# A change to a kernel

A Trainium2 kernel in raw Bass for eight cores. Each change is traced through the code before it is run; then its result is given, and at the end why.

## The inputs

The reference program's inputs, by name, type and shape, before any split over the cores:

~~~text
L0_attn_hidden_states: float32 [4, 2048, 4096]
L0_attn_Wq: float32 [4096, 4096]
L0_attn_Wk: float32 [4096, 1024]
L0_attn_Wv: float32 [4096, 1024]
L0_attn_Wo: float32 [4096, 4096]
L0_ffn_gate_qweight: int32 [4096, 1376]
L0_ffn_gate_scales: float32 [32, 11008]
L0_ffn_gate_qzeros: int32 [32, 1376]
L0_ffn_up_qweight: int32 [4096, 1376]
L0_ffn_up_scales: float32 [32, 11008]
L0_ffn_up_qzeros: int32 [32, 1376]
L0_ffn_down_qweight: int32 [11008, 512]
L0_ffn_down_scales: float32 [86, 4096]
L0_ffn_down_qzeros: int32 [86, 512]
~~~

## The kernel

This version passes the check below. Parts that the changes do not touch are left out, as marked.

~~~python
import numpy as np
from contextlib import ExitStack
import concourse.bass as bass
import concourse.mybir as mybir
from concourse.bass_utils import run_bass_kernel_spmd
F32 = mybir.dt.float32
BF16 = mybir.dt.bfloat16
I32 = mybir.dt.int32
I16 = mybir.dt.int16
ALU = mybir.AluOpType
AF = mybir.ActivationFunctionType
AX = mybir.AxisListType
# ... lines 13 to 19 left out
EPS = 1e-5
NEG = -30000.0
SCALE = float(1.0 / np.sqrt(np.float64(D)))
GROUPS = ([("V", 0, False), ("K", 0, False), ("K", 1, False), ("V", 1, False),
# ... lines 24 to 26 left out
TILES = ([(g, t) for t0 in (0, 4) for g in (0, 1) for t in range(t0, t0 + 4)]
         + [(g, t) for g in range(2, len(GROUPS)) for t in range(8)])
NT = len(TILES)
RING = 13
TILES += [(g, t) for g in range(len(GROUPS), len(GROUPS) + 8) for t in range(8)]
K_LIST = [i for i in range(NT) if GROUPS[TILES[i][0]][0] == "K"]
V_LIST = [i for i in range(NT) if GROUPS[TILES[i][0]][0] == "V"]
Q_LIST = [i for i in range(NT) if GROUPS[TILES[i][0]][0] == "Q"]
E_LIST = [i for i in range(NT) if GROUPS[TILES[i][0]][0] != "V"]
KT_LIST = [i for i in K_LIST if GROUPS[TILES[i][0]][2] or TILES[i][1] == 7]
KN = {i: n for n, i in enumerate(K_LIST)}
VN = {i: n for n, i in enumerate(V_LIST)}
QN = {i: n for n, i in enumerate(Q_LIST)}
EN = {i: n for n, i in enumerate(E_LIST)}
KTN = {i: n for n, i in enumerate(KT_LIST)}
BN = {i: n + 1 for n, i in enumerate(i for i in range(NT) if i not in QN)}
NB = len(BN)
ST_SLOT = {i: 15 + n if n < 8 else i + 1 for n, i in enumerate(V_LIST[:16])}
NG = len(GROUPS) + 8
# ... lines 46 to 57 left out
        return (80 + w // 4) * 16 + (w % 4) * 4 + kt - 80
    return (84 + w // 8) * 16 + (w % 8) * 2 + kt - 84
def down_tile_at(f):
    k = -(-(f - 4) * 5 // 12)
    return k if 4 <= f and k < 32 and 4 + k * 12 // 5 == f else None
# ... lines 63 to 68 stand in the diff
    def __init__(self):
        self.n = 0
    def next(self):
        self.n += 1
        return self.n
def build_program():
# ... lines 75 to 78 left out
    def dint(name, shape, dty):
        return nc.dram_tensor(name, shape, dty, kind="Internal").ap()
# ... lines 81 to 90 left out
    c_U = din("c_U", [128, 128], F32)
    c_cmask = din("c_cmask", [128, 128], F32)
    c_maskN = din("c_maskN", [128, 384], F32)
    c_maskF = din("c_maskF", [128, 384], F32)
# ... lines 95 to 101 stand in the diff
    h_sp = dint("h_sp", [2, 128, NF, 512], BF16)
    BASE = 16512
    XT, RG, R2, WW = BASE, BASE + 65536, BASE + 118784, BASE + 184320
    def sb(name, shape, dty, off):
        return nc.alloc_sbuf_tensor_at(name, shape, dty, offset=off)
    xt = [sb("xt0", [128, 32, 512], BF16, XT), sb("xt1", [128, 32, 512], BF16, XT + 32768)]
    oT = [sb("oT0", [128, 8, 4, 512], BF16, XT), sb("oT1", [128, 8, 4, 512], BF16, XT + 32768)]
    x1T = [sb("x1T0", [128, 32, 512], BF16, XT), sb("x1T1", [128, 32, 512], BF16, XT + 32768)]
    hb = [sb("hb0", [128, 35, 512], BF16, RG + 17408), sb("hb1", [128, 16, 512], BF16, RG),
          sb("hb2", [128, 35, 512], BF16, R2)]
    yrow = [sb(f"yrow{i}", [128, 4096], F32, XT + 16384 * i) for i in range(4)]
    P0 = XT + 49152
# ... lines 114 to 120 stand in the diff
    ring = [sb(f"ring{i}", [128, 4, 512], BF16, RG + 4096 * i) for i in range(RING)]
    ly = ([sb(f"ly{i}", [128, 512], F32, R2 + 58368 + 2048 * i) for i in range(3)]
          + [sb(f"ly{i}", [128, 512], F32, WW + 23808 + 2048 * (i - 3)) for i in range(3, 5)]
          + [sb(f"ly{i}", [128, 512], F32, RG + 40960 + 2048 * (i - 5)) for i in range(5, NLY)])
# ... lines 125 to 139 left out
    el_m = sb("el_m", [128, 512], F32, R2 + 58880)
# ... lines 141 to 147 left out
    wd.append(sb("wd3", [128, 4, 8, 128], BF16, WW + 6912))
    wst = sb("wst", [128, 93, 128], BF16, RG + 17408)
    dpk = [sb("dpk0", [128, 93, 16], I32, R2 + 59136), sb("dpk1", [128, 93, 16], I32, RG + 41216)]
    ident = sb("ident", [128, 128], BF16, WW)
    Uc = sb("Uc", [128, 128], F32, WW + 256)
# ... lines 153 to 159 stand in the diff
    cos = sb("cos", [128, 9, 64], F32, WW + 6912)
    sin = sb("sin", [128, 9, 64], F32, WW + 9216)
    sqr = [sb(f"sqr{i}", [128, 512], BF16, WW + 11520 + 1024 * i) for i in range(2)]
    qtr = [sb(f"qtr{i}", [128, 512], BF16, WW + 13568 + 1024 * i) for i in range(2)]
    ek = [sb(f"ek{i}", [128, 512], F32, WW + 15616 + 2048 * i) for i in range(2)]
    ga = [sb(f"ga{i}", [128, 512], F32, WW + 19712 + 2048 * i) for i in range(2)]
    Ts = sb("Ts", [128, 8, 128], F32, WW + 23808)
    xr = [sb(f"xr{i}", [128, 512], F32, WW + 6912 + 2048 * i) for i in range(2)]
    junk = [sb(f"junk{i}", [128, 512], BF16, WW + 11520 + 1024 * i) for i in range(4)]
    junk2 = [sb(f"junk2{i}", [128, 512], BF16, WW + 19712 + 1024 * i) for i in range(4)]
    Y = [sb(f"Y{i}", [128, 512], F32, WW + 15616 + 2048 * i) for i in range(4)]
    ss = [sb(f"ss{i}", [128, 2, 128], F32, WW + 3840 + 1024 * i) for i in range(2)]
    hst = [sb(f"hst{i}", [128, 512], BF16, WW + 6912 + 1024 * i) for i in range(4)]
    SG = [sb(f"SG{i}", [128, 512], F32, WW + 11520 + 2048 * i) for i in range(2)]
    dss = [sb(f"dss{i}", [128, 7, 128], BF16, WW + 19712 + 1792 * i) for i in range(2)]
    X1 = ([sb(f"X1{i}", [128, 512], F32, WW + 15616 + 2048 * i) for i in range(2)]
          + [sb(f"X1{i}", [128, 512], F32, WW + 23808 + 2048 * (i - 2)) for i in range(2, 4)])
    st = sb("st", [128, 2, 8, 8], F32, WW + 27904)
    lnp = [sb(f"lnp{i}", [128, 8, 7], F32, WW + 3072 + 256 * i) for i in range(2)]
    ps = es.enter_context(nc.psum_tensor("ps", [128, 8, 512], F32))
    def bank(i):
        return ps[:, i, :]
# ... lines 182 to 189 stand in the diff
    pe_T, pe_S, pe_PB, pe_VB, pe_O = (sem(n) for n in ("pe_T", "pe_S", "pe_PB", "pe_VB", "pe_O"))
    pe_x1, pe_gu, pe_dn, pe_wd = (sem(n) for n in ("pe_x1", "pe_gu", "pe_dn", "pe_wd"))
    dv_step, dv_bank, dv_nm, dv_ko, dv_sk = (sem(n) for n in ("dv_step", "dv_bank", "dv_nm", "dv_ko", "dv_sk"))
    dv_skT, dv_halo, dv_Tp, dv_T, dv_snm = (sem(n) for n in ("dv_skT", "dv_halo", "dv_Tp", "dv_T", "dv_snm"))
    dv_sq, dv_q, dv_PT, dv_P = (sem(n) for n in ("dv_sq", "dv_q", "dv_PT", "dv_P"))
    dv_eps, dv_st, dv_row, dv_te = sem("dv_eps"), sem("dv_st"), sem("dv_row"), sem("dv_te")
    dv_pk, dv_ws, dv_h = (sem(n) for n in ("dv_pk", "dv_ws", "dv_h"))
    dv_dpk, dv_wd, dv_y2, dv_st2, dv_out = (sem(n) for n in ("dv_dpk", "dv_wd", "dv_y2", "dv_st2", "dv_out"))
    ac_step, ac_e, ac_l, ac_enG, ac_G = (sem(n) for n in ("ac_step", "ac_e", "ac_l", "ac_enG", "ac_G"))
    ac_se, ac_qT, ac_PTp, ac_Sb = (sem(n) for n in ("ac_se", "ac_qT", "ac_PTp", "ac_Sb"))
    ac_O, ac_sq, ac_row, ac_te, ac_sg, ac_x1, ac_sq2, ac_out = (
        sem(n) for n in ("ac_O", "ac_sq", "ac_row", "ac_te", "ac_sg", "ac_x1", "ac_sq2", "ac_out"))
    ac_st, ac_st2 = sem("ac_st"), sem("ac_st2")
    d_c, d_cb = sem("d_c"), sem("d_cb")
    d_xp = [sem(f"d_xp{i}") for i in range(8)]
# ... lines 205 to 211 stand in the diff
    d_yst = [sem(f"d_yst{i}") for i in range(4)]
    d_ly = [sem(f"d_ly{i}") for i in range(NLY)]
    d_pk, d_ss = [sem("d_pk0"), sem("d_pk1")], [sem("d_ss0"), sem("d_ss1")]
    d_hst = [sem(f"d_hst{i}") for i in range(4)]
    d_hb = [sem(f"d_hb{i}") for i in range(len(HP))]
    d_dpk, d_dss = [sem("d_dpk0"), sem("d_dpk1")], [sem("d_dss0"), sem("d_dss1")]
    d_x1 = [sem(f"d_x1{i}") for i in range(4)]
    d_wst, d_wd = sem("d_wst"), [sem(f"d_wd{i}") for i in range(4)]
    d_out0, d_out1 = sem("d_out0"), sem("d_out1")
# ... lines 221 to 223 left out
    def kind(i):
        return GROUPS[TILES[i][0]][0] if 0 <= i < NT else None
    def main(i):
        return GROUPS[TILES[i][0]][2]
    def col(i):
# ... lines 229 to 239 stand in the diff
            if i >= 8:
                t.wait_ge(ac_G, KN[i])
                nq = sum(1 for q in Q_LIST if q < i)
                if nq:
                    t.wait_ge(dv_snm, nq)
            t.matmul(bank(i if i < 8 else 3), Uc[:], ga[i % 2][:], start=True, stop=True).then_inc(pe_G, 1)
        def dense_mm(i, c, b):
            g, tt = TILES[i]
            w_ = ring[(8 * g + c) % RING] if g else first_w[c]
            for j in range(4 * c, 4 * c + 4):
                if i >= NT:
                    x = oT[tt // 4][:, c, tt % 4, (j % 4) * 128:(j % 4 + 1) * 128]
                else:
                    x = (xt if main(i) else xp)[tt // 4][:, j, (tt % 4) * 128:(tt % 4 + 1) * 128]
                mm = t.matmul(bank(b), x, w_[:, j % 4, :], start=(j == 0), stop=(j == 31))
            return mm
        def dense(i):
            g, tt = TILES[i]
# ... lines 258 to 264 stand in the diff
                t.wait_ge(dv_bank, BN[i - 2])
            for c in range(8):
                if tt == 0:
                    n = 8 * g + c
                    t.wait_ge(d_ring[n % RING], 16 * ring_use(n))
                if i == 32:
                    t.wait_ge(d_xp[c], 32)
                elif i == 36:
                    t.wait_ge(d_xm1[c], 32)
                if i in (NT, NT + 4) and c == 0:
                    t.wait_ge(d_oT[tt // 4], 112)
                if NT <= i < NT + 8 and c == 7:
                    t.wait_ge(ac_O, 57 + tt)
                mm = dense_mm(i, c, i % 2)
                if i >= 8 * NG - 4 and c % 2 == 0:
                    row_quarter(4 * (i - 8 * NG + 4) + c // 2)
                if c == 7:
                    mm.then_inc(pe_dense, 1)
                elif tt == 7:
                    mm.then_inc(pe_w, 1)
        def key_transposes(i):
            n = KTN[i]
            src = ko if main(i) else None
# ... lines 288 to 291 left out
            if main(i):
                t.wait_ge(dv_ko, KN[i] + 1)
# ... lines 294 to 296 left out
            for h in range(4):
                mm = t.transpose(TBb[:, 512 + h * 128:512 + (h + 1) * 128],
                                 sqr[i % 2][:, h * 128:(h + 1) * 128], ident[:])
                if src is not None:
                    mm = t.transpose(TBb[:, h * 128:(h + 1) * 128],
                                     src[:, tok(i), h * 128:(h + 1) * 128], ident[:])
            mm.then_inc(pe_KT, 1)
        def state_sum(i):
            n, tt = VN[i], tok(i)
            t.wait_ge(dv_ko, n + 1)
            t.wait_ge(ac_G, 4)
            t.wait_ge(dv_bank, BN[i])
# ... lines 309 to 311 left out
            for h in range(4):
                mm = t.matmul(ps[:, 6, h * 128:(h + 1) * 128], ko_p[:, tt, h * 128:(h + 1) * 128],
                              v_[:, h * 128:(h + 1) * 128], start=True, stop=True)
            mm.then_inc(pe_D, 1)
        def q_transposes(i):
# ... lines 317 to 322 left out
            for h in range(4):
                mm = t.transpose(TBb[:, 512 + h * 128:512 + (h + 1) * 128],
                                 sqr[i % 2][:, h * 128:(h + 1) * 128], ident[:])
            for h in range(4):
                mm = t.transpose(TBb[:, h * 128:(h + 1) * 128],
                                 qtr[i % 2][:, h * 128:(h + 1) * 128], ident[:])
            mm.then_inc(pe_T, 1)
        def scores(i):
            n, tt = QN[i], tok(i)
            if n % 32 == 0:
                t.wait_ge(dv_halo, col(i) // 4 + 1)
                t.wait_ge(ac_G, 16 + 8 * (col(i) // 4 + 1))
# ... lines 335 to 339 left out
            for h in range(4):
                mm = t.matmul(ps[:, 3 + h // 2, (h % 2) * 192:(h % 2 + 1) * 192],
                              sqT[n % 2][:, h * 128:(h + 1) * 128],
                              skT[:, col(i) % 4, tt * 128:tt * 128 + 192], start=True, stop=True)
            mm.then_inc(pe_S, 1)
        def weights_T(i):
            n, tt, kv = QN[i], tok(i), col(i) % 4
            t.matmul(bank(5), koT[:, kv, tt * 128:(tt + 1) * 128], qT[n % 3][:], start=True, stop=True)
            t.wait_ge(dv_P, n + 1)
            for h in range(4):
                mm = t.matmul(ps[:, 5, h * 128:(h + 1) * 128], Pm[n % 2][:, h, 128:256], ident[:],
                              start=False, stop=True, skip_group_check=True)
            mm.then_inc(pe_PB, 1)
            for h in range(4):
                mm = t.matmul(ps[:, 6, h * 64:(h + 1) * 64], Pm[n % 2][:, h, 0:128], ident[:, 0:64],
                              start=True, stop=True)
            if tt < 7:
                if n // 8 * 7 + tt:
                    t.wait_ge(dv_T, n // 8 * 7 + tt)
                mm = t.matmul(ps[:, 4, 384:512], ko[:, tt, kv * 128:(kv + 1) * 128],
                              vv[:, tt, kv * 128:(kv + 1) * 128], start=True, stop=True)
            mm.then_inc(pe_VB, 1)
        def outputs(i):
            n, tt, kv = QN[i], tok(i), col(i) % 4
            t.wait_ge(dv_PT, n + 1)
            t.wait_ge(ac_PTp, n + 1)
            t.matmul(bank(7), vv[:, tt, kv * 128:(kv + 1) * 128], PT[n % 2][:], start=True, stop=True)
            vp = vh[:, col(i) // 4, :] if tt == 0 else vv[:, tt - 1, :]
            t.matmul(bank(7).rearrange("p (h q) -> p h q", h=4)[:, :, 0:64],
                     vp[:, kv * 128:(kv + 1) * 128], PTp[n % 2][:],
                     start=False, stop=True, skip_group_check=True)
            t.matmul(bank(7), Sb[n % 2][:], qT[n % 3][:], start=False, stop=True,
                     skip_group_check=True).then_inc(pe_O, 1)
        def post(i):
# ... lines 374 to 385 left out
            if kind(i - 1) == "K" and i > 12:
                gsum(i - 1)
            if kind(i - 1) == "Q":
                q_transposes(i - 1)
        def row_quarter(n):
# ... lines 391 to 396 left out
            tb = ps[:, 4 + q, :].bitcast(BF16)
            for j in range(8):
                mm = t.transpose(tb[:, j * 128:(j + 1) * 128],
                                 xrow[r % 4][:].rearrange("t a b -> t (a b)")
                                 .rearrange("t (p j) -> t j p", j=32)[:, 8 * q + j, :], ident[:])
            mm.then_inc(pe_x1, 1)
        for c in range(8):
            t.wait_ge(d_xp[c], 16)
            t.wait_ge(d_xm1[c], 16)
            for i in range(8):
                if i == 4:
                    t.wait_ge(d_ring[(8 + c) % RING], 16)
                mm = dense_mm(i, c, i)
                if c == 7:
                    mm.then_inc(pe_dense, 1)
        for c in range(8):
            if c % 2 == 0:
                t.wait_ge(d_xq[c // 2], 16)
            for i in range(8, 12):
                if c == 0:
                    t.wait_ge(dv_bank, BN[i - 8])
# ... lines 418 to 431 stand in the diff
            b = 2 * ((u + 1) % 4)
            t.wait_ge(dv_ws, f + 1)
            if u < 3:
                t.wait_ge(dv_te, (8, 15, 16)[u])
                t.wait_ge(ac_te, (8, 15, 16)[u])
            elif u == 3:
                t.wait_ge(dv_bank, NB + 64)
            for mat in range(2):
# ... lines 440 to 444 left out
                for kt in range(32):
                    if u == 0 and kt % 4 == 2:
                        row_quarter(16 + 8 * mat + kt // 4)
                    mm = t.matmul(bank(b + mat), ws[f % 4][:, mat * 33 + kt, :], x1T[half][:, kt, :],
                                  start=(kt == 0), stop=(kt == 31))
                mm.then_inc(pe_gu, 1)
        def down_mm(G, tt, c, kt):
            return t.matmul(bank(down_bank(G, tt)), hb_at(kt, kt + 1)[:, 0, tt * 128:(tt + 1) * 128],
                            wd[(11 * G + c) % 4][:, :, kt - CH[c][0], :], start=(kt == 0), stop=(kt == NF - 1))
# ... lines 454 to 460 stand in the diff
                    if G % 8 == 0:
                        for n, piece in enumerate(HP):
                            if piece[0] == kt:
                                t.wait_ge(d_hb[n], 16 * (G // 8 + 1))
                    for tt in range(4):
                        if kt == 0 and G < 2:
                            t.wait_ge(dv_h, 169 + 2 * G + tt // 2)
                        elif kt == 0:
                            t.wait_ge(dv_y2, 4 * (G - 2) + tt + 1)
                        mm = down_mm(G, tt, c, kt)
                        if kt == NF - 1:
                            mm.then_inc(pe_dn, 1)
# ... lines 473 to 479 stand in the diff
                for kt in range(*CH[c]):
                    mm = down_mm(15, tt, c, kt)
            mm.then_inc(pe_dn, 1)
    def dve_program(v):
        step = Count()
        def heads(b):
            return bank(b).rearrange("p (h d) -> p h d", h=4)
        def stat_of(what, i):
# ... lines 488 to 493 stand in the diff
            tt = tok(i) if main(i) else 8
            src = heads(bank_of(i))
            cs = cos[:, tt, :].unsqueeze(1).broadcast_to([128, 8, 64])
            sn = sin[:, tt, :].unsqueeze(1).broadcast_to([128, 4, 64])
            dst = Bb[:].rearrange("p (h d) -> p h d", h=4)
            v.wait_ge(d_c, 48)
            v.tensor_tensor(out=Ab[:].rearrange("p (e d) -> p e d", e=8),
                            in0=bank(bank_of(i)).rearrange("p (e d) -> p e d", e=8), in1=cs, op=ALU.mult)
# ... lines 502 to 504 left out
        def rope_sum(i):
            Ab, Bb = (A_m, B_m) if main(i) else (A_p, B_p)
            return v.tensor_tensor(out=sqr[i % 2][:], in0=Ab[:], in1=Bb[:], op=ALU.add)
        def k_front(i):
            if i not in KTN:
                negmax(i).then_inc(dv_nm, 1)
                return
            negmax(i)
            if KTN[i]:
                v.wait_ge(dv_sk, KTN[i])
            rope_products(i).then_inc(dv_nm, 1)
        def k_gate(i):
            if i in KTN:
# ... lines 518 to 520 left out
                v.wait_ge(dv_nm, EN[i] + 1)
                rope_sum(i).then_inc(dv_sk, 1)
            v.wait_ge(ac_l, KN[i] + 1)
            v.scalar_tensor_tensor(out=ga[i % 2][:], in0=bank(bank_of(i)), scalar=0.0, in1=ga[i % 2][:],
                                   op0=ALU.min, op1=ALU.subtract).then_inc(dv_bank, 1)
        def k_norm(i):
            n = KN[i]
            v.wait_ge(ac_e, EN[i] + 1)
# ... lines 529 to 532 left out
            dst = ko if main(i) else ko_p
            if 8 <= n < 16:
                v.wait_ge(pe_D, n - 7)
            for h in range(4):
                s = slice(h * 128, (h + 1) * 128)
                ins = v.scalar_tensor_tensor(out=dst[:, tok(i), s], in0=ek[i % 2][:, s],
                                             scalar=stat[:, 2, i % 2, h:h + 1], in1=ga[i % 2][:, s],
                                             op0=ALU.mult, op1=ALU.mult)
            ins.then_inc(dv_ko, 1)
        def k_evac(i):
# ... lines 543 to 546 left out
            if main(i):
                v.tensor_copy(out=koT[:, :, tok(i) * 128:(tok(i) + 1) * 128], in_=dec)
                v.tensor_copy(out=skT[:, :, 64 + tok(i) * 128:64 + (tok(i) + 1) * 128],
                              in_=rot).then_inc(dv_skT, 1)
            else:
                kc = col(i)
                v.tensor_copy(out=skTh[:, kc * 4:kc * 4 + 4, :], in_=rot[:, :, 64:128]).then_inc(dv_skT, 1)
        def halo(kc):
            v.wait_ge(dv_skT, 2)
            if kc:
                v.wait_ge(pe_S, 32)
            v.tensor_copy(out=skT[:, :, 0:64], in_=skTh[:, kc * 4:kc * 4 + 4, :]).then_inc(dv_halo, 1)
        def v_evac(i):
            n, tt = VN[i], tok(i)
            v.wait_ge(pe_dense, i + 1)
            if main(i):
# ... lines 563 to 565 left out
            elif tt == 7:
# ... lines 567 to 571 left out
            v.tensor_scalar(out=dst, in0=bank(bank_of(i)), scalar1=0.5, scalar2=0.0,
                            op0=ALU.mult, op1=ALU.add).then_inc(dv_bank, 1)
        def pre_state(i):
            n, tt, kc = VN[i], tok(i), VN[i] // 8
            v.wait_ge(pe_D, n + 1)
            if tt == 0:
                v.tensor_copy(out=Ts[:, kc * 4:kc * 4 + 4, :], in_=heads(6)).then_inc(dv_Tp, 1)
                return
            v.wait_ge(d_el[kc], 16 * tt)
# ... lines 581 to 587 stand in the diff
        def s_mask(i):
            n = QN[i]
            mk = maskF if tok(i) == 0 else maskN
            v.wait_ge(pe_S, n + 1)
            if n:
                v.wait_ge(ac_se, n)
            for b in range(2):
                ins = v.scalar_tensor_tensor(
                    out=sws[:, 2 * b:2 * b + 2, :].rearrange("p h c -> p (h c)"),
                    in0=ps[:, 3 + b, 0:384], scalar=SCALE, in1=mk[:], op0=ALU.mult, op1=ALU.add)
            ins.then_inc(dv_step, 1)
# ... lines 599 to 603 left out
        def s_norm(i):
# ... lines 605 to 608 left out
            for h in range(4):
                ins = v.tensor_scalar(out=Pm[n % 2][:, h, 64:256], in0=Pm[n % 2][:, h, 64:256],
                                      scalar1=stat[:, 5, i % 2, h:h + 1], scalar2=0.0,
                                      op0=ALU.mult, op1=ALU.add)
            ins.then_inc(dv_P, 1)
# ... lines 614 to 621 left out
        def q_sum(i):
# ... lines 623 to 625 left out
            v.wait_ge(dv_nm, EN[i] + 1)
            rope_sum(i).then_inc(dv_sq, 1)
        def q_norm(i):
            n = QN[i]
            kv = col(i) % 4
            v.wait_ge(ac_e, EN[i] + 1)
            v.reciprocal(out=stat_of(2, i), in_=stat_of(1, i)).then_inc(dv_step, 1)
            v.wait_ge(dv_step, step.next())
            v.wait_ge(ac_G, 16 + 8 * (col(i) // 4 + 1))
            for h in range(4):
                s = slice(h * 128, (h + 1) * 128)
                ins = v.scalar_tensor_tensor(out=qtr[i % 2][:, s], in0=ek[i % 2][:, s],
                                             scalar=stat[:, 2, i % 2, h:h + 1],
                                             in1=eG[:, tok(i), kv * 128:(kv + 1) * 128],
                                             op0=ALU.mult, op1=ALU.mult)
            ins.then_inc(dv_q, 1)
        def state(i):
            n = QN[i]
            kv = col(i)
            v.wait_ge(pe_VB, n + 1)
            v.wait_ge(ac_Sb, n + 1)
            if tok(i):
                v.wait_ge(dv_T, n // 8 * 7 + tok(i))
            v.wait_ge(d_el[kv // 4], 128)
            v.wait_ge(d_el[2 + kv // 4], 128)
            v.scalar_tensor_tensor(out=Ts[:, kv, :], in0=Ts[:, kv, :], scalar=el_before(i),
                                   in1=ps[:, 4, 384:512], op0=ALU.mult, op1=ALU.add).then_inc(dv_T, 1)
        def q_slot(i):
# ... lines 654 to 671 left out
            if kind(i - 3) == "Q" and tok(i - 3) < 7:
                state(i - 3)
        v_evac(0)
        v_evac(1)
# ... lines 676 to 689 stand in the diff
            v_evac(i)
        k_norm(7)
        for i in range(12, NT):
            if kind(i) == "V":
                v_evac(i)
            if kind(i) == "K":
                k_front(i)
# ... lines 697 to 706 left out
            if i == 34:
                v.wait_ge(d_cb, 64)
                halo(0)
                for b in range(2):
                    ins = v.memset(Pm[b][:, :, 0:64], 0.0)
            if i == 84:
                halo(1)
        def dq(f, p):
            b, z = f % 4, f % 2
            w16 = ws[b][:].bitcast(I16)
            if p < 4:
# ... lines 718 to 725 left out
                ins = v.tensor_scalar(out=w16[:, :, p * 32:(p + 1) * 32],
# ... lines 727 to 729 left out
                if p == 3:
                    ins.then_inc(dv_pk, 1)
            elif p < 6:
# ... lines 733 to 738 left out
            else:
# ... lines 740 to 743 left out
                ins = v.tensor_tensor(out=ws[b][:, j0:j0 + 16, :], in0=w16[:, j0:j0 + 16, :],
                                      in1=ss[z][:, m, :].unsqueeze(1).broadcast_to([128, 16, 128]),
                                      op=ALU.mult)
                if p == 9:
                    ins.then_inc(dv_ws, 1)
        def row_var(p, r, done, sums):
            z = lnp[p]
# ... lines 751 to 758 left out
        def row_pieces(r):
# ... lines 760 to 762 left out
            for g in (0, 2, 4, 5, 6):
                n = 7 * r + g
                v.wait_ge(d_ly[n % NLY], 16 * (n // NLY + 1))
                ins = v.tensor_scalar(out=xrow[r % 4][:, 4 * g:4 * g + 4, :].rearrange("p a b -> p (a b)"),
                                      in0=ly[n % NLY][:], scalar1=lnp[0][:, r, 2:3],
                                      scalar2=lnp[0][:, r, 4:5], op0=ALU.add, op1=ALU.mult)
            ins.then_inc(dv_row, 1)
        def row_evac(r):
            for q in (0, 2):
                v.wait_ge(pe_x1, 4 * r + q + 1)
                v.tensor_copy(out=x1T[r // 4][:, 8 * q:8 * q + 8, r % 4 * 128:(r % 4 + 1) * 128],
                              in_=ps[:, 4 + q, :].bitcast(BF16).rearrange("p (j t) -> p j t", j=8)
                              ).then_inc(dv_te, 1)
        for b in range(2):
            ins = v.memset(lnp[b][:, :, 6:7], EPS)
        ins.then_inc(dv_eps, 1)
        for w in range(64):
# ... lines 780 to 785 stand in the diff
                v.wait_ge(d_yst[w % 4], 16 * (w // 4))
# ... lines 787 to 793 stand in the diff
                v.wait_ge(ac_O, 64)
                v.wait_ge(d_ost[0], 16 * 28)
                v.wait_ge(d_ost[1], 16 * 28)
# ... lines 797 to 804 stand in the diff
            row_evac(r)
        def h_mult(u):
            v.wait_ge(ac_sg, u + 1)
            v.wait_ge(pe_gu, 2 * u + 2)
            if u >= 4:
                v.wait_ge(d_hst[u % 4], 16 * (u // 4))
            v.tensor_tensor(out=hst[u % 4][:], in0=bank(2 * ((u + 1) % 4) + 1), in1=SG[u % 2][:],
                            op=ALU.mult).then_inc(dv_h, 1)
        def dq_down(k):
# ... lines 814 to 821 left out
            for p in range(4):
                ins = v.tensor_scalar(out=w16[:, :, p * 32:(p + 1) * 32], in0=dpk[b][:].bitcast(I16),
                                      scalar1=4 * p, scalar2=15,
                                      op0=ALU.logical_shift_right, op1=ALU.bitwise_and)
            ins.then_inc(dv_dpk, 1)
            v.wait_ge(dv_dpk, k + 1)
            for s, (k0, k1) in enumerate(SEG):
                ins = v.tensor_tensor(out=w16[:, k0:k1, :], in0=w16[:, k0:k1, :],
                                      in1=w16[:, 86 + s, :].unsqueeze(1).broadcast_to([128, k1 - k0, 128]),
                                      op=ALU.subtract)
            ins.then_inc(dv_step, 1)
            v.wait_ge(dv_step, step.next())
            v.wait_ge(d_dss[b], 16 * (k // 2 + 1))
            for s, (k0, k1) in enumerate(SEG):
                ins = v.tensor_tensor(out=wst[:, k0:k1, :], in0=w16[:, k0:k1, :],
                                      in1=dss[b][:, s, :].unsqueeze(1).broadcast_to([128, k1 - k0, 128]),
                                      op=ALU.mult)
            ins.then_inc(dv_wd, 1)
# ... lines 840 to 851 left out
                    dq(f + 2, p)
            if f >= 3 and f + 3 < NF:
                for p in range(10):
                    dq(f + 3, p)
# ... lines 856 to 862 stand in the diff
            G, tt = z // 4, z % 4
            if z == 32:
                v.wait_ge(d_out0, 16 * 16)
            v.wait_ge(ac_x1, z + 1)
            v.wait_ge(pe_dn, z + 1)
            v.tensor_tensor(out=yrow[tt][:, 512 * (G % 8):512 * (G % 8) + 512], in0=bank(down_bank(G, tt)),
                            in1=X1[tt][:], op=ALU.add).then_inc(dv_y2, 1)
            if G == 15:
                row_var(1, 4 + tt, dv_st2, ac_sq2)
                out_rows(4 + tt)
            elif z == 31:
# ... lines 874 to 876 left out
    def act_program(a):
        step = Count()
        def exps(i):
            a.wait_ge(dv_nm, EN[i] + 1)
            for h in range(4):
                s = slice(h * 128, (h + 1) * 128)
                ins = a.activation(out=ek[i % 2][:, s], in_=ps[:, bank_of(i), s], func=AF.Exp,
                                   bias=stat[:, 0, i % 2, h:h + 1], scale=1.0,
# ... lines 885 to 894 stand in the diff
            a.wait_ge(ac_step, step.next())
            a.activation(out=g[:], in_=g[:], func=AF.Ln, bias=1.0).then_inc(ac_l, 1)
        def k_decay(i):
            n = KN[i]
            G = bank(i if i < 8 else 3)
            a.wait_ge(pe_G, n + 1)
# ... lines 901 to 911 stand in the diff
            if n < 56:
                if n >= 2:
                    a.wait_ge(d_ost[n % 2], 16 * (n // 2))
                dst = ost[n % 2][:]
            else:
                if tt >= 4:
                    a.wait_ge(pe_dense, NT)
                dst = oT[tt // 4][:, 7, tt % 4, :]
            a.activation(out=dst, in_=bank(7), func=AF.Copy).then_inc(ac_O, 1)
# ... lines 921 to 929 left out
        def s_exps(i):
# ... lines 931 to 934 left out
            for h in range(4):
                ins = a.activation(out=Pm[n % 2][:, h, 64:256], in_=sws[:, h, :], func=AF.Exp,
                                   bias=stat[:, 3, i % 2, h:h + 1], scale=1.0,
                                   accum_out=stat[:, 4, i % 2, h:h + 1])
            ins.then_inc(ac_se, 1)
        def prev_evac(i):
# ... lines 941 to 944 left out
            a.activation(out=PTp[n % 2][:], in_=ps[:, 6, 0:256].rearrange("p (h q) -> p h q", h=4),
                         func=AF.Copy).then_inc(ac_PTp, 1)
        def state_bf(i):
            n, kv = QN[i], col(i)
            if n >= 2:
                a.wait_ge(pe_O, n - 1)
            a.wait_ge(d_el[kv // 4], 128)
            a.wait_ge(d_el[2 + kv // 4], 128)
            a.wait_ge(dv_Tp, 16)
            if tok(i):
                a.wait_ge(dv_T, n // 8 * 7 + tok(i))
            a.activation(out=Sb[n % 2][:], in_=Ts[:, kv, :], func=AF.Identity,
                         scale=el_before(i)).then_inc(ac_Sb, 1)
# ... lines 958 to 970 left out
        k_front(4)
        k_front(5)
        k_decay(4)
        k_front(6)
        k_decay(5)
        k_front(7)
        k_decay(6)
        k_decay(7)
        for i in range(12, NT):
            if kind(i - 1) == "K" and i > 12:
                k_decay(i - 1)
            if kind(i) == "K":
                k_front(i)
# ... lines 984 to 991 left out
        def row_std(p, r, var, done):
            z = lnp[p]
# ... lines 994 to 997 left out
            a.activation(out=z[:, r, 4:5], in_=z[:, r, 4:5], func=AF.Exp, scale=-0.5).then_inc(ac_step, 1)
# ... lines 999 to 1001 left out
        def row_pieces(r):
# ... lines 1003 to 1005 left out
            for g in (1, 3, 7):
# ... lines 1007 to 1009 left out
                ins = a.activation(out=xrow[r % 4][:, 4 * g:4 * g + 4, :].rearrange("p a b -> p (a b)"),
                                   in_=Y[r % 4][:] if g == 7 else ly[n % NLY][:], func=AF.Identity,
                                   scale=lnp[0][:, r, 4:5], bias=lnp[0][:, r, 5:6])
            ins.then_inc(ac_row, 1)
        def row_evac(r):
            for q in (1, 3):
                a.wait_ge(pe_x1, 4 * r + q + 1)
                a.activation(out=x1T[r // 4][:, 8 * q:8 * q + 8, r % 4 * 128:(r % 4 + 1) * 128],
                             in_=ps[:, 4 + q, :].bitcast(BF16).rearrange("p (j t) -> p j t", j=8),
                             func=AF.Copy).then_inc(ac_te, 1)
# ... lines 1020 to 1029 stand in the diff
                row_std(0, w - 56, dv_st, ac_st)
                row_pieces(w - 56)
        for r in range(4, 8):
            row_evac(r)
        for u in range(len(GU)):
# ... lines 1035 to 1037 left out
            a.activation(out=SG[u % 2][:], in_=bank(2 * ((u + 1) % 4)), func=AF.Silu).then_inc(ac_sg, 1)
        def residual(z):
            G, tt = z // 4, z % 4
            r = 4 * (G // 8) + tt
            a.wait_ge(d_x1[tt], 16 * (G + 1))
            a.activation(out=X1[tt][:], in_=X1[tt][:], func=AF.Identity,
                         scale=lnp[0][:, r, 4:5], bias=lnp[0][:, r, 5:6]).then_inc(ac_x1, 1)
        def out_rows(r):
# ... lines 1046 to 1052 stand in the diff
            residual(tt)
        for z in range(64):
            G, tt = z // 4, z % 4
            a.wait_ge(dv_y2, z + 1)
            sums(yrow[tt][:, 512 * (G % 8):512 * (G % 8) + 512], junk2, z, 4 * (G // 8) + tt, G % 8, ac_sq2)
            if G < 15:
                residual(z + 4)
            if G == 15:
                out_rows(4 + tt)
            elif z == 31:
                for r in range(4):
                    out_rows(r)
    def pool_program(g):
        def w_chunk(n):
            c = n % 8
            if n >= 8 + RING:
                g.wait_ge(pe_w if (n - RING) % 8 < 7 else pe_dense, w_freed(n - RING))
            g.dma_start(out=ring[n % RING][:] if n >= 8 else first_w[c][:],
                        in_=(wqkv[SLAB_OF[n // 8]] if n < NT else wo_t[n // 8 - 16])[:, 4 * c:4 * c + 4, :]
                        ).then_inc(d_ring[n % RING] if n >= 8 else d_xm1[c], 16)
# ... lines 1073 to 1087 left out
        for n in range(16, 8 * NG):
            w_chunk(n)
            if n == 20:
                g.wait_ge(pe_dense, 12)
                for c in range(4):
                    m_chunk(0, c)
            elif n == 25:
                for c in range(4, 8):
# ... lines 1096 to 1107 stand in the diff
            if k < 2:
                g.wait_ge(ac_row, 8)
                g.wait_ge(dv_row, 8)
                for b in range(4):
                    g.wait_ge(d_yst[b], 16 * 16)
# ... lines 1113 to 1117 left out
        for z in range(64):
            G, tt = z // 4, z % 4
            if G:
                g.wait_ge(dv_y2, z - 3)
            g.dma_start(out=X1[tt][:], in_=y_sp[4 * (G // 8) + tt][:, 512 * (G % 8):512 * (G % 8) + 512]
                        ).then_inc(d_x1[tt], 16)
            if z == 35:
                for r in range(4):
                    for j in (0, 2, 1, 3):
                        if j < 2:
# ... lines 1128 to 1135 stand in the diff
                y.wait_ge(dv_bank, NB + w - 1)
            y.dma_start(out=xr[w % 2][:], in_=x_res[w // 8][w % 8]).then_inc(d_xr[w % 2], 16)
        for dst, src in ((Uc, c_U), (cos, c_cos), (sin, c_sin)):
            y.dma_start(out=dst[:], in_=src).then_inc(d_c, 16)
        for i in range(NT + 4):
# ... lines 1141 to 1157 stand in the diff
                    y.wait_ge(ac_O, q + 1)
                    y.dma_start(out=o_sp[q // 8][q % 8 // 4][:, q % 4, :],
                                in_=ost[q % 2][:]).then_inc(d_ost[q % 2], 16)
            if i in (124, 128):
# ... lines 1162 to 1166 left out
                y.wait_ge(pe_dense, i)
                y.wait_ge(d_ost[0], 16 * 28)
                y.wait_ge(d_ost[1], 16 * 28)
                for kv in range(7):
                    y.dma_start(out=oT[half][:, kv, :, :], in_=o_sp[kv][half]).then_inc(d_oT[half], 16)
# ... lines 1172 to 1186 left out
        for w in range(64):
            y.wait_ge(dv_bank, NB + w + 1)
            y.dma_start(out=y_sp[w % 8][:, 512 * (w // 8):512 * (w // 8) + 512],
                        in_=Y[w % 4][:]).then_inc(d_yst[w % 4], 16)
# ... lines 1191 to 1197 left out
            elif w == 52:
# ... lines 1199 to 1201 left out
            elif w == 55:
                y.wait_ge(pe_dense, 8 * NG - 8)
                for n in range(5, NLY):
                    ly_load(n)
            elif w >= 56:
# ... lines 1207 to 1228 left out
        def wd_load(q):
            G, (k0, k1) = q // 11, CH[q % 11]
            if q >= 4:
# ... lines 1232 to 1234 left out
                else:
                    y.wait_ge(pe_wd, p // 11 * 10 + p % 11 + 1)
            y.dma_start(out=wd[q % 4][:, :, 0:k1 - k0, :],
                        in_=wd_sp[4 * (G % 8):4 * (G % 8) + 4, :, k0:k1, :].rearrange("k p t n -> p k t n")
# ... lines 1239 to 1245 left out
        for f in range(2, NF):
# ... lines 1247 to 1261 left out
            elif f == 83:
# ... lines 1263 to 1267 left out
            elif f == 84:
# ... lines 1269 to 1286 left out
                        hb_load(1, n)
        for r in range(4, 8):
            for j in (0, 2, 1, 3):
                if j < 2:
# ... lines 1291 to 1298 stand in the diff
        with nc.Block() as blk:
            blk.tensor(pe_program)
            blk.vector(dve_program)
            blk.scalar(act_program)
# ... lines 1303 to 1387 left out
~~~

## The check

Each version is built for the chip and then run in the instruction-level simulator with its race detector on. The run must end, and the outputs must be finite and agree with the reference within bounds. A version can fail by a data race, a semaphore race, a deadlock, NaN or inf, wrong values, a read of memory that it has not written, or a refusal by the build. The simulator fills memory that was never written with NaN and refuses most reads of bytes that still belong to an earlier tile.

## Change 1, to the kernel above

~~~diff
--- before.py
+++ after.py
@@ -63,6 +63,7 @@
 CH = [(8 * c, min(8 * c + 8, NF)) for c in range(11)]
 HP = [(0, 8), (8, 16), (16, 24), (24, 32), (32, 35), (35, 40), (40, 48), (48, 51), (51, 56), (56, 64),
       (64, 72), (72, 80), (80, 86)]
+OUT_AT = [0, 1280, 2560, 3328, 4096]
 def ring_use(n):
     return n // RING + (1 if n % RING >= 8 else 0)
 class Count:
@@ -95,7 +96,6 @@
     c_cos = din("c_cos", [128, 9, 64], F32)
     c_sin = din("c_sin", [128, 9, 64], F32)
     out = nc.dram_tensor("out", [M, 4096], F32, kind="ExternalOutput").ap()
-    e_sp = dint("e_sp", [2, 2, 8, 512], F32)
     o_sp = dint("o_sp", [7, 2, 128, 4, 512], BF16)
     y_sp = dint("y_sp", [8, 128, 4096], F32)
     wd_sp = dint("wd_sp", [32, 128, NF, 128], BF16)
@@ -114,7 +114,8 @@
     ko_p = sb("ko_p", [128, 8, 512], BF16, P0)
     A_p = sb("A_p", [128, 512], F32, P0 + 10240)
     B_p = sb("B_p", [128, 512], F32, P0 + 12288)
-    el_p = sb("el_p", [128, 512], F32, P0 + 14336)
+    el_p = ([sb(f"el_p{i}", [128, 512], F32, XT + 32768 + 2048 * i) for i in range(4)]
+            + [sb("el_p4", [128, 512], F32, P0 + 14336)])
     vr = ([sb(f"vr{i}", [128, 512], BF16, P0 + 8192 + 1024 * i) for i in range(2)]
           + [sb(f"vr{i}", [128, 512], BF16, XT + 40960 + 1024 * i) for i in range(2, 7)])
     first_w = [sb(f"first_w{i}", [128, 4, 512], BF16, XT + 4096 * i) for i in range(8)]
@@ -153,7 +154,7 @@
     cmask = sb("cmask", [128, 128], BF16, WW + 768)
     maskN = sb("maskN", [128, 384], BF16, WW + 1024)
     maskF = sb("maskF", [128, 384], BF16, WW + 1792)
-    el = sb("el", [128, 2, 2, 4, 8], F32, WW + 3072)
+    el = sb("el", [128, 2, 2, 8, 4], F32, WW + 3072)
     stat = sb("stat", [128, 6, 2, 4], F32, WW + 3584)
     skTh = sb("skTh", [128, 8, 64], BF16, WW + 3840)
     vh = sb("vh", [128, 2, 512], BF16, WW + 4864)
@@ -182,8 +183,12 @@
     TBb = ps[:, 2, :].bitcast(BF16)
     def down_bank(G, tt):
         return (4 * (G % 2) + 2 + tt) % 8
+    def in_block(i):
+        return NT + 8 <= i < 8 * NG - 8
     def bank_of(i):
-        return i if i < 8 else (i - 8 if i < 12 else i % 2)
+        if i < 12:
+            return i % 8
+        return 4 * (i // 4 % 2) + i % 4 if in_block(i) else i % 2
     def sem(name):
         return es.enter_context(nc.semaphore(name))
     pe_dense, pe_w, pe_G, pe_KT, pe_D = (sem(n) for n in ("pe_dense", "pe_w", "pe_G", "pe_KT", "pe_D"))
@@ -205,7 +210,7 @@
     d_xq = [sem(f"d_xq{i}") for i in range(4)]
     d_xm1 = [sem(f"d_xm1{i}") for i in range(8)]
     d_ring = [sem(f"d_ring{i}") for i in range(RING)]
-    d_elst, d_el = sem("d_elst"), [sem(f"d_el{i}") for i in range(4)]
+    d_el = [sem(f"d_el{i}") for i in range(4)]
     d_ost = [sem("d_ost0"), sem("d_ost1")]
     d_oT = [sem("d_oT0"), sem("d_oT1")]
     d_xr = [sem("d_xr0"), sem("d_xr1")]
@@ -229,11 +234,13 @@
         return GROUPS[TILES[i][0]][1]
     def tok(i):
         return TILES[i][1]
+    def el_row(n):
+        return el_m if n >= 16 else el_p[n % 5 if n < 8 else 4]
     def el_before(i):
         kv = col(i)
         if tok(i) == 0:
-            return el[:, 0, kv // 4, kv % 4, 7:8]
-        return el[:, 1, kv // 4, kv % 4, tok(i) - 1:tok(i)]
+            return el[:, 0, kv // 4, 7, kv % 4:kv % 4 + 1]
+        return el[:, 1, kv // 4, tok(i) - 1, kv % 4:kv % 4 + 1]
     def pe_program(t):
         def gsum(i):
             t.wait_ge(dv_bank, BN[i])
@@ -258,7 +265,7 @@
             if i < 14:
                 t.wait_ge(dv_bank, BN[i - 4])
             elif i >= NT + 2:
-                t.wait_ge(dv_bank, NB + i - NT - 1)
+                t.wait_ge(dv_bank, NB + i - NT - (1 if i >= 8 * NG - 6 or i < NT + 8 else 7))
             elif kind(i - 2) == "Q":
                 t.wait_ge(ac_e, EN[i - 2] + 1)
             else:
@@ -418,14 +425,33 @@
                 mm = dense_mm(i, c, i - 8)
                 if c == 7:
                     mm.then_inc(pe_dense, 1)
-            if c % 2 == 1:
+            if c in (2, 3, 5, 7):
                 t.wait_ge(d_c, 48)
-                gsum(4 + c // 2)
+                gsum(4 + (2, 3, 5, 7).index(c))
         for i in range(12, NT):
             dense(i)
             post(i)
+        def wo_block(i0):
+            for i in range(i0, i0 + 4):
+                if i >= NT + 16:
+                    t.wait_ge(dv_bank, NB + i - NT - 7)
+                elif i % 4 < 2 and i < NT + 12:
+                    t.wait_ge(dv_bank, NB + 7 + i % 4)
+            for c in range(8):
+                if i0 % 8 == 0:
+                    n = i0 + c
+                    t.wait_ge(d_ring[n % RING], 16 * ring_use(n))
+                for i in range(i0, i0 + 4):
+                    mm = dense_mm(i, c, bank_of(i))
+                    if c == 7:
+                        mm.then_inc(pe_dense, 1)
+                    elif i % 8 == 7:
+                        mm.then_inc(pe_w, 1)
         for i in range(NT, 8 * NG):
-            dense(i)
+            if not in_block(i):
+                dense(i)
+            elif i % 4 == 0:
+                wo_block(i)
             if i < NT + 4:
                 post(i)
         for u, (f, half) in enumerate(GU):
@@ -454,7 +480,7 @@
         for G in range(16):
             for c, (k0, k1) in enumerate(CH):
                 q = 11 * G + c
-                if G == 15 and c >= 8:
+                if G == 15 and c >= 7:
                     continue
                 t.wait_ge(d_wd[q % 4], 16 * (q // 4 + 1))
                 for kt in range(k0, k1):
@@ -473,7 +499,7 @@
                         elif kt == k1 - 1 and tt == 3:
                             mm.then_inc(pe_wd, 1)
         for tt in range(4):
-            for c in range(8, 11):
+            for c in range(7, 11):
                 q = 11 * 15 + c
                 if tt == 0:
                     t.wait_ge(d_wd[q % 4], 16 * (q // 4 + 1))
@@ -488,6 +514,8 @@
             return stat[:, what, i % 2, :]
         def negmax(i):
             v.wait_ge(pe_dense, i + 1)
+            if 5 < i < 8:
+                v.wait_ge(ac_e, EN[i - 2] + 1)
             return v.tensor_reduce(out=stat_of(0, i), in_=heads(bank_of(i)), axis=AX.X, op=ALU.max, negate=True)
         def rope_products(i):
             Ab, Bb = (A_m, B_m) if main(i) else (A_p, B_p)
@@ -581,7 +609,7 @@
             v.wait_ge(dv_Tp, n)
             for h in range(4):
                 ins = v.scalar_tensor_tensor(out=Ts[:, kc * 4 + h, :], in0=Ts[:, kc * 4 + h, :],
-                                             scalar=el[:, 0, kc, h, tt - 1:tt],
+                                             scalar=el[:, 0, kc, tt - 1, h:h + 1],
                                              in1=ps[:, 6, h * 128:(h + 1) * 128],
                                              op0=ALU.mult, op1=ALU.add)
             ins.then_inc(dv_Tp, 1)
@@ -676,14 +704,14 @@
         v_evac(2)
         k_front(4)
         v_evac(3)
+        k_front(5)
         k_gate(4)
-        k_front(5)
         k_gate(5)
+        k_front(6)
         k_norm(4)
-        k_front(6)
+        k_front(7)
         k_gate(6)
         k_norm(5)
-        k_front(7)
         k_gate(7)
         k_norm(6)
         for i in range(8, 12):
@@ -780,6 +808,8 @@
             i = NT + w
             if w < 4:
                 q_slot(i)
+            if w >= 60:
+                row_evac(w - 60)
             v.wait_ge(pe_dense, i + 1)
             v.wait_ge(d_xr[w % 2], 16 * (w // 2 + 1))
             if w >= 4:
@@ -787,7 +817,7 @@
                 v.wait_ge(ac_sq, w - 3)
             if w >= 60:
                 v.wait_ge(ac_row, w - 59)
-            v.tensor_tensor(out=Y[w % 4][:], in0=bank(i % 2), in1=xr[w % 2][:],
+            v.tensor_tensor(out=Y[w % 4][:], in0=bank(bank_of(i)), in1=xr[w % 2][:],
                             op=ALU.add).then_inc(dv_bank, 1)
             if w == 5:
                 v.wait_ge(pe_O, 64)
@@ -797,8 +827,6 @@
             if 8 <= w < 28:
                 dq((w - 8) // 10, (w - 8) % 10)
             if w >= 56:
-                if w >= 60:
-                    row_evac(w - 60)
                 row_var(0, w - 56, dv_st, ac_sq)
                 row_pieces(w - 56)
         for r in range(4, 8):
@@ -856,7 +884,7 @@
         def out_rows(r):
             v.wait_ge(ac_st2, r + 1)
             for j in range(2):
-                y_ = yrow[r % 4][:, 1024 * j:1024 * j + 1024]
+                y_ = yrow[r % 4][:, OUT_AT[j]:OUT_AT[j + 1]]
                 v.tensor_scalar(out=y_, in0=y_, scalar1=lnp[1][:, r, 2:3], scalar2=lnp[1][:, r, 4:5],
                                 op0=ALU.add, op1=ALU.mult).then_inc(dv_out, 1)
         for z in range(64):
@@ -885,10 +913,10 @@
                                    accum_out=stat[:, 1, i % 2, h:h + 1])
             ins.then_inc(ac_e, 1)
         def k_front(i):
+            if KN[i] >= 2:
+                a.wait_ge(dv_ko, KN[i] - 1)
             exps(i)
             g = ga[i % 2]
-            if KN[i] >= 2:
-                a.wait_ge(dv_ko, KN[i] - 1)
             a.activation(out=g[:], in_=bank(bank_of(i)), func=AF.Abs).then_inc(ac_step, 1)
             a.wait_ge(ac_step, step.next())
             a.activation(out=g[:], in_=g[:], func=AF.Exp, scale=-1.0).then_inc(ac_step, 1)
@@ -901,11 +929,11 @@
             a.activation(out=ga[i % 2][:], in_=G, func=AF.Exp, scale=-1.0).then_inc(ac_enG, 1)
             if main(i):
                 a.activation(out=eG[:, tok(i), :], in_=G, func=AF.Exp)
-            row = el_m if main(i) else el_p
-            if n:
-                a.wait_ge(d_elst, 16 * n)
-            a.activation(out=row[96:128, :], in_=ps[96:128, i if i < 8 else 3, :],
-                         func=AF.Exp).then_inc(ac_G, 1)
+            m = n - 5 if n < 8 else (4 if n == 8 else n - 1)
+            if m >= 0 and n != 16:
+                a.wait_ge(d_el[m // 8], 16 * (m % 8 + 1))
+            a.activation(out=el_row(n)[96:128, :].rearrange("p (d h) -> p h d", h=4), in_=ps[96:128, i if i < 8 else 3, :]
+                         .rearrange("p (h d) -> p h d", h=4), func=AF.Exp).then_inc(ac_G, 1)
         def o_evac(i):
             n, tt = QN[i], tok(i)
             a.wait_ge(pe_O, n + 1)
@@ -1020,10 +1048,10 @@
         for w in range(64):
             if w < 4:
                 q_slot(NT + w)
+            if w >= 60:
+                row_evac(w - 60)
             a.wait_ge(dv_bank, NB + w + 1)
             sums(Y[w % 4][:], junk, w, w % 8, w // 8, ac_sq)
-            if w >= 60:
-                row_evac(w - 60)
             if w == 56:
                 a.wait_ge(dv_eps, 1)
             if w >= 56:
@@ -1046,7 +1074,7 @@
             row_std(1, r, dv_st2, ac_st2)
             a.wait_ge(ac_st2, r + 1)
             for j in range(2, 4):
-                y_ = yrow[r % 4][:, 1024 * j:1024 * j + 1024]
+                y_ = yrow[r % 4][:, OUT_AT[j]:OUT_AT[j + 1]]
                 a.activation(out=y_, in_=y_, func=AF.Identity, scale=lnp[1][:, r, 4:5],
                              bias=lnp[1][:, r, 5:6]).then_inc(ac_out, 1)
         for tt in range(4):
@@ -1096,12 +1124,12 @@
                     m_chunk(0, c)
             elif n == 34:
                 g.wait_ge(pe_D, 8)
+                g.wait_ge(d_el[0], 128)
                 for c in range(4):
                     m_chunk(1, c)
             elif n == 44:
                 g.wait_ge(dv_Tp, 16)
-                g.wait_ge(ac_G, 16)
-                g.wait_ge(d_elst, 16 * 16)
+                g.wait_ge(d_el[1], 128)
                 for c in range(4, 8):
                     m_chunk(1, c)
         def scales(k):
@@ -1128,8 +1156,9 @@
                             g.wait_ge(dv_out, 2 * r + j + 1)
                         else:
                             g.wait_ge(ac_out, 2 * r + j - 1)
-                        g.dma_start(out=out[128 * r:128 * r + 128, 1024 * j:1024 * j + 1024],
-                                    in_=yrow[r][:, 1024 * j:1024 * j + 1024]).then_inc(d_out0, 16)
+                        g.wait_ge(pe_wd, 80 + 2 * r + (0, 2, 1, 3).index(j) // 2)
+                        g.dma_start(out=out[128 * r:128 * r + 128, OUT_AT[j]:OUT_AT[j + 1]],
+                                    in_=yrow[r][:, OUT_AT[j]:OUT_AT[j + 1]]).then_inc(d_out0, 16)
     def sp_program(y):
         def xr_load(w):
             if w >= 2:
@@ -1141,17 +1170,12 @@
             if kind(i - 1) == "K":
                 k = i - 1
                 n = KN[k]
-                row = el_m if main(k) else el_p
                 y.wait_ge(ac_G, n + 1)
-                y.dma_start(out=e_sp[n // 16][n // 8 % 2][tok(k):tok(k) + 1, :],
-                            in_=row[127:128, :]).then_inc(d_elst, 16)
-                y.wait_ge(d_elst, 16 * (n + 1))
                 if n % 8:
                     y.wait_ge(d_el[n // 8], 16 * (n % 8))
-                with nc.allow_non_contiguous_dma(reason="a column of decays for each head"):
-                    y.dma_start(out=el[:, n // 16, n // 8 % 2, :, tok(k):tok(k) + 1],
-                                in_=e_sp[n // 16][n // 8 % 2][tok(k):tok(k) + 1, :]
-                                .rearrange("t (h d) -> d h t", h=4)).then_inc(d_el[n // 8], 16)
+                with nc.allow_non_contiguous_dma(reason="a row's decays to the partitions"):
+                    y.dma_start(out=el[:, n // 16, n // 8 % 2, tok(k), :],
+                                in_=el_row(n)[127:128, :]).then_inc(d_el[n // 8], 16)
             if kind(i - 4) == "Q":
                 q = QN[i - 4]
                 if q < 56:
@@ -1291,8 +1315,8 @@
                     y.wait_ge(dv_out, 2 * r + j + 1)
                 else:
                     y.wait_ge(ac_out, 2 * r + j - 1)
-                y.dma_start(out=out[128 * r:128 * r + 128, 1024 * j:1024 * j + 1024],
-                            in_=yrow[r - 4][:, 1024 * j:1024 * j + 1024]).then_inc(d_out1, 16)
+                y.dma_start(out=out[128 * r:128 * r + 128, OUT_AT[j]:OUT_AT[j + 1]],
+                            in_=yrow[r - 4][:, OUT_AT[j]:OUT_AT[j + 1]]).then_inc(d_out1, 16)
         y.wait_ge(d_out0, 16 * 16)
         y.wait_ge(d_out1, 16 * 16)
     with es:
~~~

### Trace

1. Hunks in order.
 - `OUT_AT` sets new output column cuts, and `e_sp` goes.
 - `el_p` becomes five rows; `el` is [128,2,2,8,4].
 - `in_block`/`bank_of` use eight PSUM banks for tiles NT+8 to 8*NG-9.
 - `d_elst` goes; `el_row` and `el_before` are new indexing.
 - The `dense` wait offset becomes 1 or 7, `gsum` moves to c 2,3,5,7, and `wo_block` is new.
 - The down tail starts at c=7.
 - `negmax` gains an `ac_e` wait; `pre_state` is reindexed; the DVE order for tiles 4 to 7 changes.
 - `row_evac` moves earlier on DVE and ACT.
 - ACT `k_front` waits on `dv_ko` before `exps`.
 - `k_decay` writes permuted rows and waits on `d_el`.
 - Pool waits change, with a new `pe_wd` wait before the output stores. SP makes one DMA per decay row.

2. `OUT_AT`: do the writers and stores agree? DVE takes j=0,1 (columns 0 to 2560) and ACT j=2,3 (2560 to 4096). Both store loops use the same cuts behind `dv_out`/`ac_out`. All 4096 columns are covered once.

3. `el_p` bytes. Rows 0 to 3 lie at XT+32768 to XT+40960. `first_w` ends at XT+32768 and `vr[2]` starts at XT+40960, so they meet no printed early buffer; lines 125 to 139 are left out. xt1 chunks 0 to 3 arrive later, behind `g.wait_ge(d_el[0], 128)`, by which time rows n=0..7 have been read. `el_p4` falls under chunk 7, behind `d_el[1]` at 128, that is n=8..15. The dropped `ac_G` wait is implied, since SP waits `ac_G` n+1 before each of those DMAs.

4. Row reuse in `k_decay`. n=0..3 use rows 0..3 (m negative) and n=4 uses row 4. n=5 rewrites row 0 with m=0, waiting `d_el[0]`≥16, which is n=0's DMA. n=7 waits 48. n=8 rewrites row 4 with m=4 and waits 80. n=9 waits `d_el[1]`≥16, and n=17 waits `d_el[2]`≥16. n=16 is the first use of `el_m`; ACT has then waited `pe_G`≥17, behind all earlier matmuls, since TensorE matmuls complete in program order according to the Trainium skill. SP keeps one DMA per `d_el` semaphore in flight through `16 * (n % 8)`, so counts cannot mix.

5. Decay layout. ACT writes column d*4+h from PSUM column h*128+d. The DMA reads [1,512] in that order into [128,4], giving partition d the four heads. `pre_state` reads `[tt-1, h]` after `d_el[kc]`≥16*tt, and `el_before` reads `[7, kv%4]` or `[tok-1, kv%4]`. The values agree. The two DMA sides have equal counts (512) but different shapes; the Trainium skill does not say that they must match. This stays a small open build risk. The source row is contiguous within one partition, and the destination's partitions are dim 0.

6. DVE order for tiles 4 to 7: front4, evac3, front5, gate4, gate5, front6, norm4, front7, gate6, norm5, gate7, norm6. Does front6 overwrite the stat slot of tile 4? `negmax(6)` waits `ac_e` for tile 4, so the bias has been read. Could `exps(6)` overwrite the sum or `ek[0]` before norm4? ACT now waits `dv_ko`≥1 before `exps`, and that is norm4.

7. Is there a cycle there? norm4 needs decay4, which precedes ACT front6. decay4 needs gsum(4) at c=2, which waits `dv_bank`≥5 (gate4, already passed). gate6 needs ACT front6, freed by norm4. norm5 needs decay5 and gsum(5), after gate5. gate7 needs ACT front7, which waits norm5, earlier on DVE. norm6 needs gsum(6) after gate6. gsum(7) waits gate7. In later trips the moved wait names the norm of the K tile two earlier in `K_LIST`, which the old code already needed before `ac_l` of tile i. No cycle shows.

8. `wo_block` numbers. `n < NT` paired with `n // 8 - 16` gives NT=128 and NG=24, so the block range is 136 to 183. Block 136 uses banks 0..3; tiles 136 and 137 wait NB+7 and NB+8, the evacuations of 134 and 135. Are banks 2..7 clear of attention? `ac_O`≥64 was waited at tile 135, and the last DVE `state` precedes NB+5 on DVE. Block 140 takes banks 4..7, so those waits cover it too. Tile 144 (bank 0) waits NB+9, the evacuation of 136; tile 147 waits NB+12, that of 139; tile 180 waits NB+45, that of 172, also bank 4.

9. Leaving the block: 184 waits NB+49 (tile 176, bank 0), 185 waits NB+50 (tile 177, bank 1), 186 waits NB+57 (tile 184). `row_quarter` enters banks 4..7 at 188, after NB+59, so 180..183 are out. DVE reads `bank(bank_of(i))`, matching the writers.

10. Ring: at i0=136, n=136+c equals 8*g+c for g=17. Tiles 136..139 wait for all eight chunks, which fit in 13 slots; the second half frees each by `pe_w` at tile 143 or by `pe_dense` for c=7. The counts remain seven and eight per group.

11. `row_evac` at w=60 waits `pe_x1` 1 and 3 on DVE, 2 and 4 on ACT, all posted within dense(188). That tile needs only w=58 and rows finished at w=56. Does the early write to `x1T[0]` race with oT0? Those transposes follow dense(187), oT0's last reader, on TensorE. Closed by that FIFO.

12. Down tail: q=172..175 occupy slots 0..3 together. Loading 175 needs q=171 (c=6) freed, `pe_wd` 157, which the main loop still increments. c=7 needs no later `pe_wd`. Each tt ends with its `pe_dn`.

13. Pool's `pe_wd` wait runs from 80 to 87, that is G=8 up to c=6. DVE z=32 waits for those stores. Does PE need z=32 to get there? G=8 needs `dv_y2` 25..28 only, and the X1 loads to z=35 have been issued already. It proceeds.

14. Weighing: every traced reuse has its line, and no certain failure follows. The riskiest new access is the eight-bank block meeting the attention banks and the later `row_quarter`; `t.wait_ge(dv_bank, NB + i - NT - 7)`, with NB+7/NB+8, the `ac_O` waits and NB+59 at tile 188, closes it. What is left is the unequal-shape DMA and unseen buffers near XT+32768. The forecast is a pass.

Verdict before the run: it passes the check (chance of passing: 80 in 100).

### Result

The version read memory that it had not written, or went out of bounds.

~~~text
RuntimeError: Attempt to read data for sbuf tensor el_151 (id: 114) accessed memory that's potentially conflicting with
  - lnp1_196 (line 106, 
~~~

## Trying a fix

The message says `el_151` (id 114) was read where `lnp1_196` (line 106) may own the bytes; it is cut there. DVE's `memset(lnp[b][:, :, 6:7], EPS)` precedes the `w` loop, while `q_slot(129)` at `w` 1 still runs `state(126)`. With token 6 and column 7, `el_before` now reads `el[:, 1, 1, 5, 3]`: float 119, WW+3548. That is `lnp1[:, 7, 6]`: 3328+196+24. The old layout read float 125, past `lnp1`'s end at WW+3552; the change to [128, 2, 2, 8, 4] exposed the overlap. ACT's `state_bf(126)` reads the same word. The memsets must follow both engines' last decay reads. After `ac_O` reaches 64 at `w` 5 does that, keeps the new layout, and precedes every printed use at `w` 56.

~~~diff
--- before.py
+++ after.py
@@ -802,7 +802,4 @@
                               in_=ps[:, 4 + q, :].bitcast(BF16).rearrange("p (j t) -> p j t", j=8)
                               ).then_inc(dv_te, 1)
-        for b in range(2):
-            ins = v.memset(lnp[b][:, :, 6:7], EPS)
-        ins.then_inc(dv_eps, 1)
         for w in range(64):
             i = NT + w
@@ -825,4 +822,7 @@
                 v.wait_ge(d_ost[0], 16 * 28)
                 v.wait_ge(d_ost[1], 16 * 28)
+                for b in range(2):
+                    ins = v.memset(lnp[b][:, :, 6:7], EPS)
+                ins.then_inc(dv_eps, 1)
             if 8 <= w < 28:
                 dq((w - 8) // 10, (w - 8) % 10)
~~~

DVE passes `state(126)` before `w` 5, and its `ac_O` wait covers ACT's `state_bf` reads, so no decay word is overwritten early. `dv_eps` is still posted once, and ACT waits for it only at `w` 56, so no cycle arises and no space is added. The remaining risk is a fault hidden behind this stop: the eight-bank block, the early `row_evac` or the down tail. Their traced waits hold, so a pass is likelier than not. Chance of passing: 83 in 100.

The patched version passed the check.

The run confirms that moving the memsets cures the fault; it was not run on a chip. No part of the change is given up. "must follow both engines' last decay reads" is too strong: token 7's read, at WW+3564, lies past `lnp1`. That `ac_O` covers the `state_bf` reads rests on left-out lines, but `state(126)` waits for `ac_Sb` 63, which already covers the colliding ACT read.

## Why change 1 failed

The rule is the check's: most reads, through the earlier tensor, of bytes that a later tensor has written are refused, and this read of `el` was one of them. ACT's `state_bf(126)` waits for `dv_T` 55, which `state(125)` supplies after the early memset, so ACT's read always came too late; it is likely the one reported. Before the change only the layout, and no wait, kept the two apart. By the code, a chip would be harmed: 1e-5 would silently replace the decay (not run).

The trace in hindsight. The forecast of a pass was wrong. Step 5 is where the search stopped short: "The values agree." It checked that writer and readers index the new `el` alike, but not which bytes those indices now name, nor what else lies there. No step visited `lnp`, although `WW + 3072 + 256 * i` is printed and equals the address of `el` for i=0.

Counted from the start of `lnp1`, column 7 now reads bytes 128+16(tok-1)+12 for tokens 1 to 7, and the memset writes 28r+24 for the eight rows. Setting the two lists side by side gives one collision, at 220: token 6 and row 7.

Step 14 ranked the PSUM block as the riskiest access. Its sentence "What is left is the unequal-shape DMA and unseen buffers near XT+32768" is false: the printed overlap of `el` with `lnp` at WW+3072 was also left, and it decided the run. The recounted numbers in steps 8 to 13 hold. Step 3 has a slip: `vr[2]` starts at XT+43008 (`XT + 40960 + 1024 * i` with i=2), not at XT+40960; rows 0 to 3 still stay clear of it.

To carry over. When a change permutes the layout of a buffer that shares addresses with another, recompute the byte offsets of the late reads against the other buffer's early writes, even if writer and reader indices agree.
